# A change to a kernel

A Trainium2 kernel in raw Bass. Each change is traced through the code before it is run; then its result is given, and at the end why.

## The inputs

From the reference program:

~~~python
kernel_name = 'mk_seq_postln_d1_jaxref_r8_56b916'
_drawn_inputs = setup_inputs
def setup_inputs(seed: int=0):
    np.random.seed(seed)
    _w = jnp.asarray
    def _L0_attn_setup():
        import jax, jax.numpy as jnp
        import numpy as np
        D_MODEL = 256
        N_QUERY = 4
        N_HEAD = 8
        D_HEAD = D_MODEL // (N_QUERY * N_HEAD)
        D_KV = D_HEAD * N_HEAD
        BATCH, SEQ = (2, 256)
        key = jax.random.key(seed)
        ks = jax.random.split(key, 5)
        w_scale = 1.0 / np.sqrt(D_MODEL).astype(np.float32)
        x = jax.random.normal(ks[0], (BATCH, SEQ, D_MODEL), jnp.float32)
        Wq = jax.random.normal(ks[1], (D_MODEL, D_MODEL), jnp.float32) * w_scale
        Wk = jax.random.normal(ks[2], (D_KV, D_MODEL), jnp.float32) * w_scale
        Wv = jax.random.normal(ks[3], (D_KV, D_MODEL), jnp.float32) * w_scale
        memory = jax.random.normal(ks[4], (D_KV, D_KV), jnp.float32) * 0.02
        memory_norm = jnp.ones((D_KV, 1), jnp.float32)
        memory_weight = jnp.ones((1,), jnp.float32)
        return dict(x=x, Wq=Wq, Wk=Wk, Wv=Wv, memory=memory, memory_norm=memory_norm, memory_weight=memory_weight)
    _L0_attn_in = _L0_attn_setup()
    def _L0_ffn_setup():
        import jax, jax.numpy as jnp
        import numpy as np
        D_MODEL = 256
        D_EXPERT = 1024
        EPS = 1e-08
        def ternary_quant(w):
            scale = jnp.mean(jnp.abs(w)) + EPS
            q = jnp.clip(jnp.round(w / scale), -1.0, 1.0) * scale
            return w + jax.lax.stop_gradient(q - w)
        key = jax.random.key(seed)
        k_x, k_up, k_gate, k_down = jax.random.split(key, 4)
        std_in = 1.0 / np.sqrt(D_MODEL)
        std_exp = 1.0 / np.sqrt(D_EXPERT)
        return {'x': jax.random.normal(k_x, (4, 256, D_MODEL), dtype=jnp.float32), 'W_up': jax.random.normal(k_up, (D_EXPERT, D_MODEL), dtype=jnp.float32) * std_in, 'W_gate': jax.random.normal(k_gate, (D_EXPERT, D_MODEL), dtype=jnp.float32) * std_in, 'W_down': jax.random.normal(k_down, (D_MODEL, D_EXPERT), dtype=jnp.float32) * std_exp}
    _L0_ffn_in = _L0_ffn_setup()
    _d = {'L0_attn_x': _L0_attn_in['x'], 'L0_attn_Wq': _L0_attn_in['Wq'], 'L0_attn_Wk': _L0_attn_in['Wk'], 'L0_attn_Wv': _L0_attn_in['Wv'], 'L0_attn_memory': _L0_attn_in['memory'], 'L0_attn_memory_norm': _L0_attn_in['memory_norm'], 'L0_attn_memory_weight': _L0_attn_in['memory_weight'], 'L0_ffn_W_up': _L0_ffn_in['W_up'], 'L0_ffn_W_gate': _L0_ffn_in['W_gate'], 'L0_ffn_W_down': _L0_ffn_in['W_down']}
    _x0 = _d['L0_attn_x']
    _d['L0_attn_x'] = jax.random.normal(jax.random.fold_in(jax.random.key(seed), 1), (2, 1024, 256), dtype=_x0.dtype)
    del _x0
    return _d
def setup_inputs(seed=0):
    import zlib
    import numpy as np
    out = dict(_drawn_inputs(seed))
    spreads = {'L0_attn_memory_norm': (1.0, 0.2)}
    factors = {}
    for name, (base, spread) in spreads.items():
        noise = np.random.default_rng([zlib.crc32(name.encode()), seed]).standard_normal(out[name].shape)
        drawn = base * np.exp(spread * noise) if base else spread * noise
        out[name] = jnp.asarray(drawn.astype(out[name].dtype))
    for name, factor in factors.items():
        out[name] = (out[name] * factor).astype(out[name].dtype)
    return out
~~~

## The kernel

This version passes the check below. Parts that the changes do not touch are left out, as marked.

~~~python
from contextlib import ExitStack
import concourse.bass as bass
from concourse import mybir
F32 = mybir.dt.float32
BF16 = mybir.dt.bfloat16
FP16 = mybir.dt.float16
ALU = mybir.AluOpType
ACT = mybir.ActivationFunctionType
AX = mybir.AxisListType
P = 128
BATCH, SEQ, DM = 2, 1024, 256
NQ, NH, DH = 4, 8, 8
DKV = NH * DH
DE = 1024
SCALE = float(1.0 / (DH ** 0.5))
LN_EPS = 1e-5
Q_EPS = 1e-8
PIECES = 3
HALF = 512
CHUNKS = BATCH * SEQ // HALF
TPC = HALF // P
KC = DM // P
PROD_ROWS = PIECES * PIECES * DH
MAX_ROW = 96
ROWS = MAX_ROW + PIECES
TB = SEQ // P
HG = 4
ITERS = (SEQ // HALF) * NQ
QUADS = 4 * ITERS
TILES = TB * HG
PAIRS = HG * TPC
PSLOTS = 16
VW = 32
ER = DE // P
CONSTS = 9
FINE = 2.0 ** -11
def attention_ffn_kernel(nc, x, Wq, Wk, Wv, memory, memory_norm, memory_weight, W_up, W_gate, W_down, out):
    with ExitStack() as ctx:
        def sb(name, shape, dt=F32):
            return ctx.enter_context(nc.sbuf_tensor(name, shape, dt))
        def sem(name):
            return ctx.enter_context(nc.semaphore(name))
# ... lines 43 to 51 left out
        ones = sb("ones", [P, P])
# ... lines 53 to 59 left out
        WT = sb("WT", [P, KC, 3 * P])
        memd = sb("memd", [P, 130])
        pcs = [sb(f"pcs{j}", [P, PIECES, HALF], BF16) for j in range(3)]
        rest = [sb(f"rest{j}", [P, HALF]) for j in range(3)]
# ... lines 64 to 71 left out
        wsum = sb("wsum", [P, 3])
        wscale = sb("wscale", [P, 3, 3])
# ... lines 74 to 88 left out
        ps = ctx.enter_context(nc.psum_tensor("ps", [P, 8, HALF], F32))
        DOWN_BANKS = (6, 7)
        ACC, MISC_SLOT, SEL0 = 7, 20, 64
        MISC = 4 + MISC_SLOT % 3
        def x_bank(ch, kc):
            return kc if ch < 2 else 4 + kc
        def proj_bank(ch, j):
            return ((2, 3, 4, 5), (6, 7, 4, 5), (6, 7, 5, 4), (6, 7, 5, 4))[ch][j]
        def mem_bank(ch, st):
            return st % 2 if ch < 2 else 4 + st % 2
        def slot_of(t):
            return t + (t >= MISC_SLOT)
        qd = nc.dram_tensor("q_pieces", (PIECES, BATCH, ITERS, DKV, HALF), BF16, kind="Internal").ap()
        kd = nc.dram_tensor("k_pieces", (PIECES, BATCH, DKV, SEQ), BF16, kind="Internal").ap()
# ... lines 103 to 105 left out
        ident_ready, const_ready = sem("ident_ready"), sem("const_ready")
# ... lines 107 to 109 left out
        rest_done, mid_done, lo_done = sem("rest_done"), sem("mid_done"), sem("lo_done")
        neg_done, exp_done, em_done, sig_done = sem("neg_done"), sem("exp_done"), sem("em_done"), sem("sig_done")
        pc_out = [sem(f"pc_out{j}") for j in range(3)]
        mem_ready, mem_scaled, xr_done = sem("mem_ready"), sem("mem_scaled"), sem("xr_done")
        w_step, rm_step = sem("w_step"), sem("rm_step")
        kop_in = [sem(f"kop_in{b}") for b in range(BATCH)]
        qop_in = [sem(f"qop_in{c}") for c in range(4)]
        mrow_in = [sem(f"mrow_in{c}") for c in range(4)]
        score_a, max_done = sem("score_a"), sem("max_done")
        split_step, mt_ready, mt_copied = sem("split_step"), sem("mt_ready"), sem("mt_copied")
        score_b, prob_done, pv_done = sem("score_b"), sem("prob_done"), sem("pv_done")
        acc_saved, sel_ready, rden_done, sel_used = sem("acc_saved"), sem("sel_ready"), sem("rden_done"), sem("sel_used")
        f_in, fsum_done, fsum_all, fscale_step = sem("f_in"), sem("fsum_done"), sem("fsum_all"), sem("fscale_step")
        f_in2, tern_step = sem("f_in2"), sem("tern_step")
        tt_ready, tt_copied, fine_done = sem("tt_ready"), sem("tt_copied"), sem("fine_done")
# ... lines 125 to 133 left out
        def fraw_to(w):
            return fraw[:, :].rearrange("p (c e) -> p c e", c=KC) if w == 2 else fraw[:, :]
        def at(i, c, k):
            return i + (c + k) // 4, (c + k) % 4
        def is_last(i):
            return isinstance(i, int) and i == ITERS - 1
        def chunk(g):
            b, hs = g % 2, g // 2
            return b, hs, slice(TB * b + TPC * hs, TB * b + TPC * (hs + 1))
        def zbank(g, kc):
            return (2 if g == 0 else 4) + kc
        def is_first(i, c):
            return isinstance(i, int) and 4 * i + c == 0
        def exists(i, c, k):
            return not isinstance(i, int) or 4 * i + c + k < QUADS
        def all_quads(eng, quad):
            for c in range(4):
                quad(0, c)
            with eng.Fori(1, ITERS - 1) as i:
                for c in range(4):
                    quad(i, c)
            for c in range(4):
                quad(ITERS - 1, c)
        block = ctx.enter_context(nc.Block())
        @block.sync
        def _(sp):
            sp.dma_start(wraw[:, 0:2, :], Wq.rearrange("(c p) d -> p c d", p=P)).then_inc(w_in, 16)
            sp.dma_start(wraw[0:DKV, 2, :], Wk).then_inc(w_in, 16)
            sp.dma_start(wraw[DKV:P, 2, :], Wv).then_inc(w_in, 16)
            for ch in range(CHUNKS):
                sp.dma_start(xr[:, TPC * ch:TPC * (ch + 1), :], x_t[:, TPC * ch:TPC * (ch + 1), :]).then_inc(x_in[ch], 16)
            sp.wait_ge(memd_zero, 1)
            for k in range(2):
                sp.dma_start(memd[DKV * k:DKV * (k + 1), DKV * k:DKV * (k + 1)], memory).then_inc(mem_in, 16)
                sp.dma_start(memd[DKV * k:DKV * (k + 1), P + k:P + k + 1], memory_norm).then_inc(mem_in, 16)
            sp.dma_start(w1[:, 0:1], memory_weight.rearrange("(o n) -> o n", o=1).broadcast_to([P, 1])).then_inc(mw_in, 16)
            def load_qop(i, c):
                b, hg = c // 2, c % 2
                for a in range(PIECES):
                    src = qd[a, b, i, hg * HG * DH:(hg + 1) * HG * DH, :].rearrange("(h d) s -> d h s", d=DH)
                    for k in range(PIECES):
                        r = DH * (PIECES * a + k)
                        sp.dma_start(qop[r:r + DH, c, :, :], src).then_inc(qop_in[c], 16)
            for ch in range(CHUNKS):
                b, hs = ch // 2, ch % 2
                for j in range(3):
                    sp.wait_ge(lo_done, 3 * ch + j + 1)
                    if j < 2:
                        dst = qd[:, b, hs * NQ + 2 * j:hs * NQ + 2 * j + 2].rearrange("a n f s -> (n f) a s")
                        sp.dma_start(dst, pcs[j][:, :, :]).then_inc(pc_out[j], 16)
                    else:
                        dst = kd[:, b, :, hs * HALF:(hs + 1) * HALF].rearrange("a f s -> f a s")
                        sp.dma_start(dst, pcs[2][0:DKV, :, :]).then_inc(pc_out[j], 16)
                if ch == 0:
                    sp.wait_ge(zero_rows, 2)
# ... lines 189 to 202 left out
            for j in range(2):
                sp.wait_ge(pc_out[j], 16 * CHUNKS)
            def move_max(i, c):
                sp.wait_ge(mt_copied, 4 * i + c + 1)
                for a in range(PIECES):
                    sp.dma_start(qop[MAX_ROW + a:MAX_ROW + a + 1, c, :, :].rearrange("o h s -> o (h s)"),
                                 mrow[PAIRS * a:PAIRS * (a + 1), c % 2, :]).then_inc(mrow_in[c], 16)
            def quad(i, c):
                if exists(i, c, 3):
                    if not is_first(i, c):
                        sp.wait_ge(score_b, TILES * (4 * i + c))
                    load_qop(*at(i, c, 3))
                if exists(i, c, 1):
                    move_max(*at(i, c, 1))
            move_max(0, 0)
            all_quads(sp, quad)
            for g in range(CHUNKS):
                b, _, tiles = chunk(g)
                sp.wait_ge(yout_done, TPC * (g + 1))
                sp.dma_start(out_t[:, tiles, :], yout[:, b, :, :]).then_inc(out_done[b], 16)
            for b in range(BATCH):
                sp.wait_ge(out_done[b], 16 * (SEQ // HALF))
        @block.gpsimd
        def _(pool):
            pool.memset(identf[:, :], 0.0).then_inc(ident_ready, 1)
            pool.wait_ge(ident_ready, 1)
            pool.affine_select(out=identf[:, :], in_=identf[:, :], compare_op=ALU.not_equal, fill=1.0,
                               base=0, pattern=[[-1, P]], channel_multiplier=1).then_inc(ident_ready, 1)
            pool.wait_ge(ident_ready, 2)
            pool.memset(memd[:, :], 0.0).then_inc(memd_zero, 1)
            pool.tensor_copy(identb[:, :], identf[:, :]).then_inc(const_ready, 1)
            pool.memset(vop[:, :, :, :, :], 0.0).then_inc(const_ready, 1)
            pool.wait_ge(const_ready, 2)
            pool.memset(vop[:, :, :, :, DH:DH + 1], 1.0).then_inc(const_ready, 1)
            pool.memset(ones[:, :], 1.0).then_inc(const_ready, 1)
            pool.memset(negexp[:, :], -0.5).then_inc(const_ready, 1)
            pool.memset(mpc[:, :, :], 0.0).then_inc(const_ready, 1)
            pool.memset(zeros[:, :], 0.0).then_inc(const_ready, 1)
            pool.memset(coarse[:, :], 1.0 / FINE).then_inc(const_ready, 1)
            pool.wait_ge(const_ready, CONSTS - 1)
            pool.memset(kop[MAX_ROW:ROWS, :, :, :], 1.0).then_inc(const_ready, 1)
            pool.wait_ge(const_ready, CONSTS)
            def add_mem(ch):
                for st in range(TPC):
                    n = TPC * ch + st
                    pool.wait_ge(mem_scaled, n + 1)
                    pool.tensor_tensor(xr[:, n, :], xr[:, n, :], amem[:, n % 2, :], ALU.add).then_inc(xr_done, 1)
            for ch in range(CHUNKS):
                for j in range(3):
                    np_ = P if j < 2 else DKV
                    pool.wait_ge(mid_done, 3 * ch + j + 1)
                    pool.tensor_tensor(pcs[j][0:np_, 2, :], rest[j][0:np_, :], pcs[j][0:np_, 1, :], ALU.subtract).then_inc(lo_done, 1)
                if ch == 1:
                    add_mem(0)
                    add_mem(1)
                if ch > 1:
                    add_mem(ch)
            def split_max(i, c):
                q = 4 * i + c
                if not (isinstance(i, int) and q < 2):
                    pool.wait_ge(mt_ready, q - 1)
                pool.wait_ge(max_done, PAIRS * (q + 1))
                m, pc = mx[:, c % 2, :], mpc[:, c % 2, :]
                pool.tensor_tensor(pc[:, 0:PAIRS], m, zeros[:, :], ALU.add).then_inc(split_step, 1)
                pool.wait_ge(split_step, 4 * q + 1)
                pool.tensor_tensor(mrest[:, :], m, pc[:, 0:PAIRS], ALU.subtract).then_inc(split_step, 1)
                pool.wait_ge(split_step, 4 * q + 2)
                pool.tensor_tensor(pc[:, PAIRS:2 * PAIRS], mrest[:, :], zeros[:, :], ALU.add).then_inc(split_step, 1)
                pool.wait_ge(split_step, 4 * q + 3)
                pool.tensor_tensor(pc[:, 2 * PAIRS:3 * PAIRS], mrest[:, :], pc[:, PAIRS:2 * PAIRS], ALU.subtract).then_inc(split_step, 1)
            def ternary(w, part):
                if part == 0:
                    pool.wait_ge(f_in2, 16 * (w + 1))
                    pool.tensor_scalar(tneg[:, :], fraw[:, :], wscale[:, w, 2:3], None, ALU.is_lt).then_inc(tern_step, 1)
                    pool.tensor_scalar(tern[:, w, :], fraw[:, :], wscale[:, w, 1:2], None, ALU.is_gt).then_inc(tern_step, 1)
                else:
                    pool.wait_ge(tern_step, 3 * w + 2)
                    pool.tensor_tensor(tern[:, w, :], tern[:, w, :], tneg[:, :], ALU.subtract).then_inc(tern_step, 1)
                    pool.wait_ge(tern_step, 3 * w + 3)
            def quad(i, c):
                if exists(i, c, 1):
                    split_max(*at(i, c, 1))
                if isinstance(i, int) and i == 0:
                    if c == 0:
                        pool.wait_ge(fscale_step, 3)
                    ternary(c // 2, c % 2)
                if is_last(i) and c < 2:
                    ternary(2, c)
            split_max(0, 0)
            all_quads(pool, quad)
            def rsqrt(n):
                pool.wait_ge(var_done, n + 1)
                pool.tensor_tensor(rstd[:, :], rstd[:, :], negexp[:, 0:TPC], ALU.pow).then_inc(rstd_done, 1)
            def low_pieces(g):
                for kc in range(KC):
                    pool.wait_ge(zrest_done, KC * g + kc + 1)
                    pool.tensor_tensor(zp[:, g % 2, 1, kc, :], zc[:, kc, :], coarse[:, :].broadcast_to([P, HALF]), ALU.mult).then_inc(zp_done, 1)
            rsqrt(0)
            rsqrt(1)
            low_pieces(0)
            rsqrt(2)
            rsqrt(3)
            low_pieces(1)
            for g in range(CHUNKS):
                rsqrt(CHUNKS + g)
                if g + 2 < CHUNKS:
                    low_pieces(g + 2)
        @block.scalar
        def _(act):
            act.dma_start(fraw_to(0), f_dram[0]).then_inc(f_in, 16)
            for kc in range(KC):
                act.wait_ge(wt_ready, kc + 1)
                nc.scalar.activation(WT[:, kc, :], ps[:, kc, 0:3 * P], ACT.Copy).then_inc(wt_copied, 1)
            def copy_x(ch):
                for kc in range(KC):
                    act.wait_ge(xt_ready, KC * ch + kc + 1)
                    if ch >= 2:
                        act.wait_ge(proj_ready, 4 * (ch - 1))
                    nc.scalar.activation(xT[:, kc, ch % 2, :], ps[:, x_bank(ch, kc), :], ACT.Copy).then_inc(xt_copied, 1)
            def sum_weight(w):
                act.wait_ge(f_in, 16 * (w + 1))
                nc.scalar.activation(tern[:, w, :], fraw[:, :], ACT.Abs, accum_out=wsum[:, w:w + 1]).then_inc(fsum_done, 1)
                act.wait_ge(fsum_done, w + 1)
                if w < 2:
                    act.dma_start(fraw_to(w + 1), f_dram[w + 1]).then_inc(f_in, 16)
            copy_x(0)
            for ch in range(CHUNKS):
                b, hs = ch // 2, ch % 2
                for j in range(3):
                    np_ = P if j < 2 else DKV
                    act.wait_ge(proj_ready, 4 * ch + j + 1)
                    if ch:
                        act.wait_ge(pc_out[j], 16 * ch)
                    nc.scalar.activation(pcs[j][0:np_, 0, :], ps[0:np_, proj_bank(ch, j), :], ACT.Copy).then_inc(hi_done, 1)
                if ch == 0:
                    copy_x(1)
                for j in range(3):
                    np_ = P if j < 2 else DKV
                    act.wait_ge(rest_done, 3 * ch + j + 1)
                    nc.scalar.activation(pcs[j][0:np_, 1, :], rest[j][0:np_, :], ACT.Copy).then_inc(mid_done, 1)
                act.wait_ge(proj_ready, 4 * ch + 4)
                act.wait_ge(const_ready, CONSTS)
                nc.scalar.activation(vop[:, b, hs * TPC:(hs + 1) * TPC, :, 0:DH],
                                     ps[:, proj_bank(ch, 3), 0:TPC * DKV].rearrange("p (t h d) -> p t h d", t=TPC, h=NH),
                                     ACT.Copy).then_inc(v_done, 1)
                for j in range(2):
# ... lines 349 to 362 left out
            def high_pieces(g):
                for kc in range(KC):
                    act.wait_ge(zt_ready, KC * g + kc + 1)
                    if g >= 2:
                        act.wait_ge(gate_ready, ER * (g - 1))
                    nc.scalar.activation(zp[:, g % 2, 0, kc, :], ps[:, zbank(g, kc), :], ACT.Copy).then_inc(zhi_done, 1)
            def save_acc(i, c):
                q = 4 * i + c
                act.wait_ge(pv_done, TILES * (q + 1))
                if not (isinstance(i, int) and q < 2):
                    act.wait_ge(sel_ready, q - 1)
                nc.scalar.activation(acc_sb[:, c % 2, :], ps[:, ACC, :], ACT.Copy).then_inc(acc_saved, 1)
# ... lines 375 to 391 left out
            save_acc(ITERS - 1, 3)
            for g in range(CHUNKS):
                if g:
                    high_pieces(g)
                for r in range(ER):
# ... lines 397 to 399 left out
                    nc.scalar.activation(silu[r % 2][:, :], ps[:, r % 2, :], ACT.Silu,
                                         scale=wscale[:, 0, 0:1]).then_inc(silu_done, 1)
        @block.vector
        def _(dve):
# ... lines 404 to 406 left out
            def memory_weight_sigmoid():
                dve.wait_ge(w_step, 1)
                v.tensor_scalar(w1[:, 1:2], w1[:, 1:2], 1.0, None, ALU.add).then_inc(w_step, 1)
                dve.wait_ge(w_step, 2)
                v.reciprocal(w1[:, 2:3], w1[:, 1:2]).then_inc(w_step, 1)
                dve.wait_ge(w_step, 3)
                v.tensor_scalar(w1[:, 3:4], w1[:, 2:3], -1.0, 1.0, ALU.mult, ALU.add).then_inc(w_step, 1)
            def scale_mem(ch, st):
                n = TPC * ch + st
                num = ps[:, mem_bank(ch, st), 0:260].rearrange("p (f c) -> p f c", f=2)
                dve.wait_ge(mem_ready, n + 1)
                rm = rmem[:, n % 2, :].rearrange("p (f m) -> p f m", f=2)
                v.reciprocal(rm, num[:, :, P:P + 2]).then_inc(rm_step, 1)
                dve.wait_ge(rm_step, 2 * n + 1)
                v.tensor_scalar(rmem[:, n % 2, :], rmem[:, n % 2, :], w1[:, 2:3], None, ALU.mult).then_inc(rm_step, 1)
                dve.wait_ge(rm_step, 2 * n + 2)
                if n >= 2:
                    dve.wait_ge(xr_done, n - 1)
                v.tensor_tensor(amem[:, n % 2, :].rearrange("p (f m k) -> p f m k", f=2, m=2),
                                num[:, :, 0:P].rearrange("p f (m k) -> p f m k", m=2),
                                rm.unsqueeze(3).broadcast_to([P, 2, 2, DKV]), ALU.mult).then_inc(mem_scaled, 1)
            def take_rest(ch, j):
                np_ = P if j < 2 else DKV
                dve.wait_ge(hi_done, 3 * ch + j + 1)
                if ch:
                    dve.wait_ge(lo_done, 3 * (ch - 1) + j + 1)
                v.tensor_tensor(rest[j][0:np_, :], ps[0:np_, proj_bank(ch, j), :], pcs[j][0:np_, 0, :], ALU.subtract).then_inc(rest_done, 1)
            def elu(ch):
                for j in range(2):
                    dve.wait_ge(exp_done, 2 * ch + j + 1)
                    v.tensor_scalar(elu_e[j][:, :], elu_e[j][:, :], -1.0, None, ALU.add).then_inc(em_done, 1)
                for j in range(2):
                    dve.wait_ge(em_done, 2 * ch + j + 1)
                    v.scalar_tensor_tensor(out=sig[j][:, :], in0=ps[:, proj_bank(ch, j), :], scalar=0.0, in1=elu_e[j][:, :],
                                           op0=ALU.max, op1=ALU.add).then_inc(sig_done, 1)
            def take_max(i, c, pairs):
                q = 4 * i + c
                for p in pairs:
                    dve.wait_ge(score_a, PAIRS * q + p + 1)
                    if p == 0 and not (isinstance(i, int) and q < 2):
                        dve.wait_ge(split_step, 4 * (q - 1))
                    v.tensor_reduce(mx[:, c % 2, p:p + 1], ps[:, 2 * (p % 2):2 * (p % 2) + 2, :],
                                    AX.XY, ALU.max, negate=True).then_inc(max_done, 1)
            def copy_mt(i, c):
                q = 4 * i + c
                dve.wait_ge(mt_ready, q + 1)
                if not (isinstance(i, int) and q < 2):
                    if isinstance(i, int) and i == 0:
                        dve.wait_ge(mrow_in[(c - 2) % 4], 16 * PIECES)
                    elif c >= 2:
                        dve.wait_ge(mrow_in[c - 2], 16 * PIECES * (i + 1))
                    else:
                        dve.wait_ge(mrow_in[c + 2], 16 * PIECES * i)
                v.tensor_copy(mrow[:, c % 2, :], ps[0:PIECES * PAIRS, MISC, 0:P // 2].bitcast(BF16)).then_inc(mt_copied, 1)
            def normalize(i, c):
                q = 4 * i + c
                sel = ps[:, MISC, SEL0:SEL0 + TPC * HG * 9].rearrange("p (t h w) -> p t h w", t=TPC, h=HG)
                dve.wait_ge(sel_ready, q + 1)
                v.reciprocal(rden[:, :, :], sel[:, :, :, DH]).then_inc(rden_done, 1)
                dve.wait_ge(rden_done, q + 1)
                v.tensor_tensor(attn[:, i, c // 2, :, HG * DH * (c % 2):HG * DH * (c % 2 + 1)].rearrange("p t (h d) -> p t h d", h=HG),
                                sel[:, :, :, 0:DH], rden[:, :, :].unsqueeze(3).broadcast_to([P, TPC, HG, DH]),
                                ALU.mult).then_inc(sel_used, 1)
            def quad(i, c):
                split = MISC_SLOT // 2 - HG * TPC // 2
                if exists(i, c, 1):
                    take_max(*at(i, c, 1), range(PAIRS // 2, PAIRS))
                if exists(i, c, 2):
                    take_max(*at(i, c, 2), range(0, split))
                if exists(i, c, 1):
                    copy_mt(*at(i, c, 1))
                if not is_first(i, c):
                    normalize(*at(i, c, -1))
                if exists(i, c, 2):
                    take_max(*at(i, c, 2), range(split, PAIRS // 2))
                if is_last(i) and c == 2:
                    copy_weights(0, 4)
# ... lines 484 to 489 left out
            def copy_weights(k, n):
                for k in range(k, k + n):
                    dve.wait_ge(tt_ready, k + 1)
                    dst = upT[:, k // 2, k % 2, :] if k < 4 else downT[:, 4 * (k - 4):4 * (k - 3), :].rearrange("p r d -> p (r d)")
                    v.tensor_copy(dst, ps[:, k % 4, :].bitcast(BF16)).then_inc(tt_copied, 1)
                    if k < 4:
                        dve.wait_ge(tt_copied, k + 1)
                        v.tensor_scalar(upT_fine[:, k // 2, k % 2, :], dst, FINE, None, ALU.mult).then_inc(fine_done, 1)
            def layer_norm(n, y, dst, done):
                for st in range(TPC):
                    v.bn_stats(stat[:, st, :], y[:, st, :]).then_inc(stat_done, 1)
                dve.wait_ge(stat_done, 8 * n + 4)
                for st in range(TPC):
                    v.bn_aggr(mv[:, st, :], stat[:, st, :]).then_inc(stat_done, 1)
                dve.wait_ge(stat_done, 8 * n + 8)
                v.tensor_scalar(rstd[:, :], mv[:, :, 1], LN_EPS, None, ALU.add).then_inc(var_done, 1)
                dve.wait_ge(rstd_done, n + 1)
                for st in range(TPC):
                    v.tensor_scalar(dst[:, st, :], y[:, st, :], mv[:, st, 0:1], rstd[:, st:st + 1],
                                    ALU.subtract, ALU.mult).then_inc(done, 1)
            def norm_attention(g):
                b, hs, tiles = chunk(g)
                y = xr[:, tiles, :]
                dve.wait_ge(sel_used, (30, 30, 31, QUADS)[g])
                for st in range(TPC):
                    yt = y[:, st, :].rearrange("p (n k) -> p n k", n=NQ)
                    v.scalar_tensor_tensor(out=yt, in0=attn[:, NQ * hs:NQ * (hs + 1), b, st, :], scalar=w1[:, 3:4], in1=yt,
                                           op0=ALU.mult, op1=ALU.add).then_inc(y_done, 1)
                dve.wait_ge(y_done, TPC * (g + 1))
                layer_norm(g, y, y, z_done)
            def rest_pieces(g):
                for kc in range(KC):
                    dve.wait_ge(zhi_done, KC * g + kc + 1)
                    if g:
                        dve.wait_ge(zp_done, KC * g)
                    v.tensor_tensor(zc[:, kc, :], ps[:, zbank(g, kc), :], zp[:, g % 2, 0, kc, :], ALU.subtract).then_inc(zrest_done, 1)
            def make_hidden(g):
                for r in range(ER):
                    dve.wait_ge(gate_ready, ER * g + r + 1)
                    dve.wait_ge(silu_done, ER * g + r + 1)
                    v.scalar_tensor_tensor(out=hidden[:, ER * (g % 2) + r, :], in0=ps[:, 2 + r % 2, :], scalar=wscale[:, 1, 0:1],
                                           in1=silu[r % 2][:, :], op0=ALU.mult, op1=ALU.mult).then_inc(hid_done, 1)
            def add_down(g):
                _, _, tiles = chunk(g)
                for h in range(2):
                    dve.wait_ge(down_ready, 2 * g + h + 1)
                    zh = xr[:, tiles, :][:, 2 * h:2 * h + 2, :]
                    v.scalar_tensor_tensor(out=zh, in0=ps[:, DOWN_BANKS[h], :].rearrange("p (t d) -> p t d", t=2),
                                           scalar=wscale[:, 2, 0:1], in1=zh,
                                           op0=ALU.mult, op1=ALU.add).then_inc(y2_done, 1)
            def norm_out(g):
                b, _, tiles = chunk(g)
                dve.wait_ge(y2_done, 2 * (g + 1))
                if g >= 2:
                    dve.wait_ge(out_done[b], 16)
                layer_norm(CHUNKS + g, xr[:, tiles, :], yout[:, b, :, :], yout_done)
            for j in range(3):
                take_rest(0, j)
            elu(0)
            for j in range(3):
                take_rest(1, j)
            memory_weight_sigmoid()
            for st in range(TPC):
                scale_mem(0, st)
            elu(1)
            for st in range(TPC):
                scale_mem(1, st)
            for j in range(3):
                take_rest(2, j)
            take_max(0, 0, range(0, 5))
            elu(2)
            take_max(0, 0, range(5, 6))
            for st in range(TPC):
                take_max(0, 0, [6 + st])
                scale_mem(2, st)
            take_max(0, 0, range(10, 13))
            for j in range(3):
                take_max(0, 0, [13 + j])
                take_rest(3, j)
            take_max(0, 1, range(0, 3))
            elu(3)
            take_max(0, 1, [3])
            for st in range(TPC):
                take_max(0, 1, [4 + st])
                scale_mem(3, st)
            copy_mt(0, 0)
            dve.wait_ge(fsum_all, 1)
            v.tensor_scalar(wscale[:, :, 0], ps[:, MISC, 0:3], 1.0 / (DE * DM), Q_EPS, ALU.mult, ALU.add).then_inc(fscale_step, 1)
            dve.wait_ge(fscale_step, 1)
            v.tensor_scalar(wscale[:, :, 1], wscale[:, :, 0], 0.5, None, ALU.mult).then_inc(fscale_step, 1)
            v.tensor_scalar(wscale[:, :, 2], wscale[:, :, 0], -0.5, None, ALU.mult).then_inc(fscale_step, 1)
            all_quads(dve, quad)
            make_hidden(0)
            normalize(ITERS - 1, 3)
            norm_attention(3)
            rest_pieces(1)
            for g in range(CHUNKS):
                add_down(g)
                if g + 1 < CHUNKS:
                    make_hidden(g + 1)
                norm_out(g)
                if g + 2 < CHUNKS:
                    rest_pieces(g + 2)
        @block.tensor
        def _(pe):
            pe.wait_ge(ident_ready, 2)
            pe.wait_ge(w_in, 48)
            for kc in range(KC):
                for f in range(3):
                    last = pe.transpose(ps[:, kc, P * f:P * (f + 1)], wraw[:, f, P * kc:P * (kc + 1)], identf[:, :])
                last.then_inc(wt_ready, 1)
            def read_memory(ch, st):
                n = TPC * ch + st
                if st == 0:
                    pe.wait_ge(mem_in, 64)
                    pe.wait_ge(sig_done, 2 * ch + 2)
                if n == 2 * TPC:
                    pe.wait_ge(rest_done, 3 * ch + 3)
                    pe.wait_ge(v_done, ch + 1)
                elif n == 3 * TPC:
                    pe.wait_ge(rest_done, 3 * ch + 3)
                    pe.wait_ge(v_done, ch + 1)
                elif n >= 2:
                    pe.wait_ge(mem_scaled, n - 1)
                for f in range(2):
                    last = pe.matmul(ps[:, mem_bank(ch, st), 130 * f:130 * (f + 1)], sig[f][:, P * st:P * (st + 1)],
                                     memd[:, :], start=True, stop=True)
                last.then_inc(mem_ready, 1)
            def turn_x(ch, kc):
                pe.wait_ge(x_in[ch], 16)
                if ch == 0:
                    pe.wait_ge(wt_copied, kc + 1)
                elif ch == 1:
                    pe.wait_ge(xt_copied, kc + 1)
                elif ch == 2:
                    pe.wait_ge(rest_done, 3 * ch)
                    pe.wait_ge(v_done, ch)
                else:
                    pe.wait_ge(mem_scaled, TPC * ch)
                for st in range(TPC):
                    last = pe.transpose(ps[:, x_bank(ch, kc), P * st:P * (st + 1)], xr[:, TPC * ch + st, P * kc:P * (kc + 1)], identf[:, :])
                last.then_inc(xt_ready, 1)
            def project(ch, j):
                np_ = P if j < 2 else DKV
                if j == 0:
                    pe.wait_ge(xt_copied, KC * (ch + 1))
                if j < 2 and ch >= 2:
                    pe.wait_ge(sig_done, 2 * (ch - 1) + j + 1)
                if j == 2 and ch == 1:
                    pe.wait_ge(rest_done, 3)
                for kc in range(KC):
                    last = pe.matmul(ps[0:np_, proj_bank(ch, j), :], WT[:, kc, P * j:P * j + np_], xT[:, kc, ch % 2, :],
                                     start=(kc == 0), stop=(kc == KC - 1))
                last.then_inc(proj_ready, 1)
            def project_v(ch):
                if ch == 1:
                    pe.wait_ge(v_done, 1)
                for st in range(TPC):
                    for kc in range(KC):
                        last = pe.matmul(ps[:, proj_bank(ch, 3), DKV * st:DKV * (st + 1)], xT[:, kc, ch % 2, P * st:P * (st + 1)],
                                         WT[:, kc, 2 * P + DKV:3 * P], start=(kc == 0), stop=(kc == KC - 1))
                last.then_inc(proj_ready, 1)
            def max_scores(i, c, pairs):
                q, b, hg = 4 * i + c, c // 2, c % 2
                for p in pairs:
                    j, st = p // TPC, p % TPC
                    if p == 0:
                        pe.wait_ge(qop_in[c], 16 * PIECES * PIECES * (i + 1))
                        if isinstance(i, int) and i == 0 and c % 2 == 0:
                            pe.wait_ge(kop_in[b], 16 * PIECES * PIECES)
                    if not (is_first(i, c) and p < 2):
                        pe.wait_ge(max_done, PAIRS * q + p - 1)
                    for half in range(2):
                        last = pe.matmul(ps[:, 2 * (p % 2) + half, :], qop[0:MAX_ROW, c, j, P * st:P * (st + 1)],
                                         kop[0:MAX_ROW, b, HG * hg + j, HALF * half:HALF * (half + 1)], start=True, stop=True)
                    last.then_inc(score_a, 1)
            def turn_max(i, c):
                q = 4 * i + c
                pe.wait_ge(split_step, 4 * (q + 1))
                pe.transpose(ps[:, MISC, 0:P // 2].bitcast(BF16), mpc[:, c % 2, :], identb[:, :]).then_inc(mt_ready, 1)
            def misc_read(i, c):
                if exists(i, c, 1):
                    pe.wait_ge(mt_copied, 4 * i + c + 2)
                if not is_first(i, c):
                    pe.wait_ge(sel_used, 4 * i + c)
            def scores(i, c, t):
                q, b, hg, tb, j = 4 * i + c, c // 2, c % 2, t // HG, t % HG
                if t == 0:
                    pe.wait_ge(mrow_in[c], 16 * PIECES * (i + 1))
                before = slot_of(t) - 3
                if before == MISC_SLOT:
                    misc_read(i, c)
                elif before >= 0 or not is_first(i, c):
                    pe.wait_ge(prob_done, TILES * q + before + 1 - (before > MISC_SLOT))
                pe.matmul(ps[:, 4 + slot_of(t) % 3, :], kop[0:ROWS, b, HG * hg + j, P * tb:P * (tb + 1)],
                          qop[0:ROWS, c, j, :], start=True, stop=True).then_inc(score_b, 1)
            def times_v(i, c, tb):
                q, b, hg = 4 * i + c, c // 2, c % 2
                if tb == 0:
                    pe.wait_ge(acc_saved, q)
                for j in range(HG):
                    t = HG * tb + j
                    pe.wait_ge(prob_done, TILES * q + t + 1)
                    pe.matmul(ps[VW * j:VW * (j + 1), ACC, :], vop[:, b, tb, HG * hg + j, :], prob[:, t % PSLOTS, :],
                              start=(tb == 0), stop=(tb == TB - 1)).then_inc(pv_done, 1)
            def select(i, c):
                q = 4 * i + c
                pe.wait_ge(acc_saved, q + 1)
                pick = identf[:, :].rearrange("p (h r) -> p h r", h=HG)[:, :, 0:DH + 1]
                for st in range(TPC):
                    last = pe.matmul(ps[:, MISC, SEL0 + 36 * st:SEL0 + 36 * (st + 1)], acc_sb[:, c % 2, P * st:P * (st + 1)], pick,
                                     start=True, stop=True)
                last.then_inc(sel_ready, 1)
            def quad(i, c):
                for tb in range(TB):
                    if HG * tb == MISC_SLOT:
# ... lines 706 to 708 left out
                        if exists(i, c, 1):
                            turn_max(*at(i, c, 1))
                    ahead, first = (1, PAIRS // 2 + 2 * tb) if tb < TB // 2 else (2, 2 * tb - TB)
                    scores(i, c, HG * tb)
                    if exists(i, c, ahead):
                        max_scores(*at(i, c, ahead), [first])
                    scores(i, c, HG * tb + 1)
                    scores(i, c, HG * tb + 2)
                    if exists(i, c, ahead):
                        max_scores(*at(i, c, ahead), [first + 1])
                    scores(i, c, HG * tb + 3)
                    if is_last(i) and c == 2 and tb in (4, 6):
# ... lines 721 to 729 left out
            def turn_up_gate(w):
                pe.wait_ge(tern_step, 9)
                pe.wait_ge(max_done, PAIRS * QUADS)
                for kc in range(KC):
                    for r in range(ER):
                        last = pe.transpose(ps[:, KC * w + kc, :].bitcast(BF16)[:, P * r:P * (r + 1)],
                                            tern[:, w, DM * r + P * kc:DM * r + P * (kc + 1)], identb[:, :])
                    last.then_inc(tt_ready, 1)
            def turn_down():
                pe.wait_ge(tt_copied, 2)
                tdown = tern[:, 2, :].rearrange("p (k e r) -> p k e r", k=KC, r=ER)
                for h in range(2):
                    for r in range(4):
                        for kc in range(KC):
                            last = pe.transpose(ps[:, h, :].bitcast(BF16)[:, DM * r + P * kc:DM * r + P * (kc + 1)],
                                                tdown[:, kc, :, 4 * h + r], identb[:, :])
                    last.then_inc(tt_ready, 1)
            def turn_rows(g):
                _, _, tiles = chunk(g)
                pe.wait_ge(z_done, TPC * (g + 1))
                if g == 0:
                    pe.wait_ge(tt_copied, 4)
                elif g > 1:
                    pe.wait_ge(zrest_done, KC * g)
                for kc in range(KC):
                    for st in range(TPC):
                        last = pe.transpose(ps[:, zbank(g, kc), P * st:P * (st + 1)],
                                            xr[:, tiles, :][:, st, P * kc:P * (kc + 1)], identf[:, :])
                    last.then_inc(zt_ready, 1)
            def up_gate(g):
                pe.wait_ge(zp_done, KC * (g + 1))
                if g == 0:
                    pe.wait_ge(fine_done, 4)
                    pe.wait_ge(tt_copied, 6)
                for r in range(ER):
                    if ER * g + r >= 2:
                        pe.wait_ge(hid_done, ER * g + r - 1)
                    for w, ready in ((0, up_ready), (1, gate_ready)):
                        for kc in range(KC):
                            for e, wt in ((0, upT), (1, upT_fine)):
                                last = pe.matmul(ps[:, 2 * w + r % 2, :], wt[:, w, kc, P * r:P * (r + 1)], zp[:, g % 2, e, kc, :],
                                                 start=(kc == 0 and e == 0), stop=(kc == KC - 1 and e == 1))
                        last.then_inc(ready, 1)
            def down(g):
                pe.wait_ge(hid_done, ER * (g + 1))
                if g:
                    pe.wait_ge(y2_done, 2 * g)
                else:
                    pe.wait_ge(sel_used, QUADS)
                    pe.wait_ge(acc_saved, QUADS)
                for st in range(TPC):
                    for r in range(ER):
                        last = pe.matmul(ps[:, DOWN_BANKS[st // 2], DM * (st % 2):DM * (st % 2 + 1)],
                                         hidden[:, ER * (g % 2) + r, P * st:P * (st + 1)], downT[:, r, :],
                                         start=(r == 0), stop=(r == ER - 1))
                    if st % 2:
                        last.then_inc(down_ready, 1)
            for ch in range(2):
                for kc in range(KC):
                    turn_x(ch, kc)
                for j in range(3):
                    project(ch, j)
                project_v(ch)
            for st in range(TPC):
                read_memory(0, st)
            for kc in range(KC):
                turn_x(2, kc)
            for st in range(TPC):
                read_memory(1, st)
            for j in range(3):
                project(2, j)
            project_v(2)
            pe.wait_ge(mem_scaled, 2 * TPC)
            max_scores(0, 0, range(0, 6))
            for st in range(TPC):
                max_scores(0, 0, [6 + st])
                read_memory(2, st)
            for kc in range(KC):
                max_scores(0, 0, [10 + kc])
                turn_x(3, kc)
            for j in range(3):
                max_scores(0, 0, [12 + j])
                project(3, j)
            max_scores(0, 0, [15])
            project_v(3)
            max_scores(0, 1, range(0, 4))
            for st in range(TPC):
                max_scores(0, 1, [4 + st])
                read_memory(3, st)
            pe.wait_ge(mem_scaled, TPC * CHUNKS)
            pe.wait_ge(const_ready, CONSTS)
            turn_max(0, 0)
            pe.wait_ge(fsum_done, 3)
            pe.wait_ge(mt_copied, 1)
            pe.matmul(ps[:, MISC, 0:3], ones[:, :], wsum[:, :], start=True, stop=True).then_inc(fsum_all, 1)
            pe.wait_ge(fscale_step, 1)
            all_quads(pe, quad)
            times_v(ITERS - 1, 3, TB - 1)
            pe.wait_ge(prob_done, TILES * QUADS)
            up_gate(0)
            select(ITERS - 1, 3)
            for g in range(CHUNKS):
                if g + 1 < CHUNKS:
                    turn_rows(g + 1)
                down(g)
                if g + 1 < CHUNKS:
                    up_gate(g + 1)
_INS = ["L0_attn_x", "L0_attn_Wq", "L0_attn_Wk", "L0_attn_Wv", "L0_attn_memory", "L0_attn_memory_norm",
        "L0_attn_memory_weight", "L0_ffn_W_up", "L0_ffn_W_gate", "L0_ffn_W_down"]
def kernel(**inputs):
    import numpy as _np
    import concourse.bacc as _bacc
    from concourse import mybir as _mybir
    from concourse.bass_utils import run_bass_kernel_spmd as _run
    nc = _bacc.Bacc("TRN2", target_bir_lowering=False, num_devices=1)
    arrays, args = {}, []
    for name in _INS:
        a = _np.ascontiguousarray(inputs[name])
        arrays[f"in_{name}"] = a
        args.append(nc.dram_tensor(f"in_{name}", a.shape, _mybir.dt.from_np(a.dtype), kind="ExternalInput").ap())
    args.append(nc.dram_tensor("out_0", (2, 1024, 256), _mybir.dt.float32, kind="ExternalOutput").ap())
    attention_ffn_kernel(nc, *args)
    r = _run(nc, [arrays], core_ids=[0])
    return r.results[0]["out_0"]
~~~

## The check

Each version is built for the chip and then run in the instruction-level simulator with its race detector on. The run must end, and the outputs must be finite and agree with the reference within bounds. A version can fail by a data race, a semaphore race, a deadlock, NaN or inf, wrong values, a read of memory that it has not written, or a refusal by the build. The simulator fills memory that was never written with NaN and refuses most reads of bytes that still belong to an earlier tile.

## Change 1, to the kernel above

~~~diff
--- before.py
+++ after.py
@@ -247,16 +247,6 @@
                     n = TPC * ch + st
                     pool.wait_ge(mem_scaled, n + 1)
                     pool.tensor_tensor(xr[:, n, :], xr[:, n, :], amem[:, n % 2, :], ALU.add).then_inc(xr_done, 1)
-            for ch in range(CHUNKS):
-                for j in range(3):
-                    np_ = P if j < 2 else DKV
-                    pool.wait_ge(mid_done, 3 * ch + j + 1)
-                    pool.tensor_tensor(pcs[j][0:np_, 2, :], rest[j][0:np_, :], pcs[j][0:np_, 1, :], ALU.subtract).then_inc(lo_done, 1)
-                if ch == 1:
-                    add_mem(0)
-                    add_mem(1)
-                if ch > 1:
-                    add_mem(ch)
             def split_max(i, c):
                 q = 4 * i + c
                 if not (isinstance(i, int) and q < 2):
@@ -270,6 +260,18 @@
                 pool.tensor_tensor(pc[:, PAIRS:2 * PAIRS], mrest[:, :], zeros[:, :], ALU.add).then_inc(split_step, 1)
                 pool.wait_ge(split_step, 4 * q + 3)
                 pool.tensor_tensor(pc[:, 2 * PAIRS:3 * PAIRS], mrest[:, :], pc[:, PAIRS:2 * PAIRS], ALU.subtract).then_inc(split_step, 1)
+            for ch in range(CHUNKS):
+                for j in range(3):
+                    np_ = P if j < 2 else DKV
+                    pool.wait_ge(mid_done, 3 * ch + j + 1)
+                    pool.tensor_tensor(pcs[j][0:np_, 2, :], rest[j][0:np_, :], pcs[j][0:np_, 1, :], ALU.subtract).then_inc(lo_done, 1)
+                if ch == 1:
+                    add_mem(0)
+                    add_mem(1)
+                if ch == 3:
+                    split_max(0, 0)
+                if ch > 1:
+                    add_mem(ch)
             def ternary(w, part):
                 if part == 0:
                     pool.wait_ge(f_in2, 16 * (w + 1))
@@ -288,7 +290,6 @@
                     ternary(c // 2, c % 2)
                 if is_last(i) and c < 2:
                     ternary(2, c)
-            split_max(0, 0)
             all_quads(pool, quad)
             def rsqrt(n):
                 pool.wait_ge(var_done, n + 1)
@@ -554,11 +555,13 @@
             elu(1)
             for st in range(TPC):
                 scale_mem(1, st)
+            take_max(0, 0, [0])
             for j in range(3):
+                take_max(0, 0, [1 + j])
                 take_rest(2, j)
-            take_max(0, 0, range(0, 5))
+            take_max(0, 0, [4])
             elu(2)
-            take_max(0, 0, range(5, 6))
+            take_max(0, 0, [5])
             for st in range(TPC):
                 take_max(0, 0, [6 + st])
                 scale_mem(2, st)
@@ -572,9 +575,11 @@
             for st in range(TPC):
                 take_max(0, 1, [4 + st])
                 scale_mem(3, st)
-            copy_mt(0, 0)
-            dve.wait_ge(fsum_all, 1)
-            v.tensor_scalar(wscale[:, :, 0], ps[:, MISC, 0:3], 1.0 / (DE * DM), Q_EPS, ALU.mult, ALU.add).then_inc(fscale_step, 1)
+                if st == 1:
+                    dve.wait_ge(fsum_all, 1)
+                    v.tensor_scalar(wscale[:, :, 0], ps[:, MISC, 0:3], 1.0 / (DE * DM), Q_EPS, ALU.mult, ALU.add).then_inc(fscale_step, 1)
+                if st == 2:
+                    copy_mt(0, 0)
             dve.wait_ge(fscale_step, 1)
             v.tensor_scalar(wscale[:, :, 1], wscale[:, :, 0], 0.5, None, ALU.mult).then_inc(fscale_step, 1)
             v.tensor_scalar(wscale[:, :, 2], wscale[:, :, 0], -0.5, None, ALU.mult).then_inc(fscale_step, 1)
@@ -796,11 +801,13 @@
                 turn_x(2, kc)
             for st in range(TPC):
                 read_memory(1, st)
+            pe.wait_ge(mem_scaled, 2 * TPC)
+            max_scores(0, 0, [0, 1])
             for j in range(3):
                 project(2, j)
+                max_scores(0, 0, [2 + j])
             project_v(2)
-            pe.wait_ge(mem_scaled, 2 * TPC)
-            max_scores(0, 0, range(0, 6))
+            max_scores(0, 0, [5])
             for st in range(TPC):
                 max_scores(0, 0, [6 + st])
                 read_memory(2, st)
@@ -816,13 +823,15 @@
             for st in range(TPC):
                 max_scores(0, 1, [4 + st])
                 read_memory(3, st)
+                if st == 1:
+                    pe.wait_ge(const_ready, CONSTS)
+                    pe.wait_ge(fsum_done, 3)
+                    pe.matmul(ps[:, MISC, 0:3], ones[:, :], wsum[:, :], start=True, stop=True).then_inc(fsum_all, 1)
+                if st == 2:
+                    pe.wait_ge(fscale_step, 1)
+                    turn_max(0, 0)
+            pe.wait_ge(mt_copied, 1)
             pe.wait_ge(mem_scaled, TPC * CHUNKS)
-            pe.wait_ge(const_ready, CONSTS)
-            turn_max(0, 0)
-            pe.wait_ge(fsum_done, 3)
-            pe.wait_ge(mt_copied, 1)
-            pe.matmul(ps[:, MISC, 0:3], ones[:, :], wsum[:, :], start=True, stop=True).then_inc(fsum_all, 1)
-            pe.wait_ge(fscale_step, 1)
             all_quads(pe, quad)
             times_v(ITERS - 1, 3, TB - 1)
             pe.wait_ge(prob_done, TILES * QUADS)
~~~

### Trace

1. Hunks in order.
 - Pool: `split_max(0, 0)` moves from before `all_quads` into the chunk loop at ch == 3, between the lo pieces and `add_mem(3)`. It touches mx, mpc, mrest and split_step.
 - DVE: `take_max(0, 0, ...)` pairs 0 to 4 are spread around `take_rest(2, j)`, with pairs 4 and 5 around `elu(2)`. It touches banks 0-3 and max_done.
 - DVE: the wscale column 0 instruction moves after `scale_mem(3, 1)`, and `copy_mt(0, 0)` after `scale_mem(3, 2)`. It touches bank MISC, fsum_all, fscale_step, mt_ready and mt_copied.
 - PE: the wait `mem_scaled, 2 * TPC` and score pairs 0 to 4 move in front of and between the `project(2, j)` calls.
 - PE: the wsum matmul moves after `read_memory(3, 1)`, and `turn_max(0, 0)` after `read_memory(3, 2)`, so their order in MISC is swapped. The wait on mt_copied 1 now follows the loop.

2. Banks. MISC = 4 + 20 % 3 = 6. `max_scores` uses banks 0,1 for even pairs and 2,3 for odd ones. `proj_bank(2)` = 6,7,4,5; `proj_bank(3)` = 6,7,5,4; `mem_bank` is 0,1 for chunks 0 and 1, then 4,5. `x_bank(2)` and `x_bank(3)` are 4,5.

3. Can the earlier score pairs 0 and 1 overwrite something still being read? Banks 0,1 last held memory reads for chunks 0 and 1; `pe.wait_ge(mem_scaled, 2 * TPC)` = 8 moves along and stands before the pairs. Banks 2,3 last held chunk 0's q projections. `elu(0)` is their last DVE reader, and `read_memory(0, 0)` waited for sig_done 2. ACT's hi copy precedes the rest on DVE, and its exp precedes em_done and the sig instruction. Nothing is left reading these banks.

4. Are the operands there? Pair 0 still carries the waits `qop_in[c]` for 144 and `kop_in[b]` for 144. kop for batch 0 needs chunks 0 and 1 only, and qop (0, 0) needs chunk 0. The SP lines issuing these first loads are left out. The printed dependencies need no chunk-2 projection, so nothing printed turns the earlier wait into a cycle.

5. Interleaving of PE and DVE around chunk 2. PE: pairs 0,1, P0, 2, P1, 3, P2, 4, V, 5. DVE: 0, 1, R0, 2, R1, 3, R2, 4, elu(2), 5. Pair p needs max_done p - 1.
 - Pair 2 needs 1: DVE's pair 0, which needs no projection.
 - Pair 3 needs 2: DVE's pair 1, which stands before R0.
 - Pair 4 needs 3: DVE's pair 2, behind R0, which needs P0 through hi_done 7. P0 is earlier on PE.
 - Pair 5 needs 4: behind R1, which needs P1.
 - Pair 6 needs 5: behind R2, which needs P2.
 ACT issues its three hi copies before waiting on rest_done, so R0 gets its hi_done without R2. R0 to R2 also need lo_done 4 to 6, which pool issues before `add_mem(0)`. The v copy needs proj_ready 12, behind pair 4 only. `elu(2)` comes before DVE's pair 5; PE pair 6 needs only pair 4, and pair 7 needs max_done 6, reached after elu. The order drains. Pairs taken are 0, 1 to 3, 4, 5, each once on both engines.

6. Does the early wait for mem_scaled 8 block? `scale_mem(1, 3)` is n = 7 and needs xr_done 6. Pool gives it in `add_mem(0)` and `add_mem(1)` at ch == 1, ahead of any chunk-2 lo piece. No chunk-2 projection lies on that path.

7. Pool's `split_max(0, 0)` at ch == 3. It waits for max_done 16. DVE takes pair 15 just before `take_rest(3, 2)`, and pool has already waited for mid_done 12, which follows that rest. The wait is met before it is reached. mpc and zeros were filled before `pool.wait_ge(const_ready, CONSTS)`. Its inner waits are split_step 1, 2, 3, each on its own predecessor. mx half 0 is not rewritten until q = 2, where DVE waits for split_step 4. In `quad(0, 0)`, `split_max(0, 1)` still starts at split_step 4 and waits for 5 to 7.

8. Is `add_mem(3)` behind the split a hazard? `scale_mem(3, 0)` needs xr_done 11 and `scale_mem(3, 1)` needs 12, both from `add_mem(2)`. `scale_mem(3, 2)`, n = 14, needs 13, after the split; the split needs only max_done 16, already reached. Pool then adds n = 12 on mem_scaled 13. No circle.

9. The wsum matmul in bank 6 at st == 1. Bank 6 last held chunk 3's j = 0 projection. `read_memory(3, 0)` waits for sig_done 8, rest_done 12 and v_done 4, so hi, rest, Relu and sig reads of bank 6 are over. `fsum_done` 3 comes from ACT's `sum_weight`, whose call sites are left out; its body needs only fraw DMAs and its own earlier sum. ones is covered by const_ready.

10. Then `turn_max(0, 0)` overwrites columns 0 to 63 of bank 6, where the sums lie. `pe.wait_ge(fscale_step, 1)` directly before it means DVE's read of `ps[:, MISC, 0:3]` has completed. DVE issues that read after `scale_mem(3, 1)`, whose input PE wrote before the wsum matmul. split_step 4 is pool's step above. mt_ready then releases `copy_mt(0, 0)`, after `scale_mem(3, 2)`, which PE's `read_memory(3, 2)` feeds before turn_max.

11. Deadlock at that tail? PE: pair 4, M0, 5, M1, sum, 6, M2, fscale wait, turn, 7, M3. DVE: 4, S0, 5, S1, wscale, 6, S2, copy_mt, 7, S3. Pair 6 needs max_done 21, DVE's pair 4; M2 needs mem_scaled 13, S0; pair 7 needs 22, pair 5; M3 needs 14, S1. All lie before the copies. DVE's wscale needs only the sum matmul, and copy_mt needs only turn. No wait points forward.

12. Next users of bank 6 in `quad(0, 0)`: `scores` t = 2 has slot 2, bank 6, with before = -1 and is_first, so it has no wait of its own. `pe.wait_ge(mt_copied, 1)` remains before `all_quads`. Banks 4 and 5 are covered by the retained mem_scaled 16. The dropped late fscale_step wait was met earlier on the same PE queue.

13. wscale columns 1 and 2 are still preceded by DVE's wait for fscale_step 1, giving 3 for pool. SP's `move_max(0, 0)` waits for mt_copied 1, merely sent sooner. The Trainium skill's PSUM page warns that engines in one bank and quadrant must be semaphore-ordered; in bank 6 the chain is sig_done 8, fsum_all, fscale_step, mt_ready, mt_copied, with no gap. Accumulation is safe too: the sum uses start=True and the transpose overwrites.

14. Weighing. No fault was found in the printed lines. The riskiest access is the transpose over the weight sums in bank 6, closed by `pe.wait_ge(fscale_step, 1)` before `turn_max(0, 0)`. The remaining uncertainty is the unprinted SP order for kop of batch 0 and the place of `sum_weight`; a hang there would come first if those loads waited on chunk 2. The forecast is a pass.

Verdict before the run: it passes the check (chance of passing: 88 in 100).

### Result

The version passed the check.

## Why change 1 passed

A near version deadlocked:

~~~text
DeadlockException: Deadlock detected!
simulate(): machine quiescent with 44 timeline(s) still parked — deadlock:
  core 0 I-142: parked on SemWait { wait: SyncWait { sync_type: semaphore, id: 147, ant_name: Some("mt_copied"), wait_mode: sem_ge_imm, wait_value: Some(1), wait_reg: None }, receive_overhead_ns: 0 }
  core 0 I-2734: parked on SemWait { wait: SyncWait { sync_type: semaphore, id: 146, ant_name: Some("mt_ready"), wait_mode: sem_ge_imm, wait_value: Some(1), wait_reg: None }, receive_overhead_ns: 7 }
[cut]
~~~

From that version to this one:

~~~diff
--- before.py
+++ after.py
@@ -248,14 +248,4 @@
                     pool.wait_ge(mem_scaled, n + 1)
                     pool.tensor_tensor(xr[:, n, :], xr[:, n, :], amem[:, n % 2, :], ALU.add).then_inc(xr_done, 1)
-            for ch in range(CHUNKS):
-                for j in range(3):
-                    np_ = P if j < 2 else DKV
-                    pool.wait_ge(mid_done, 3 * ch + j + 1)
-                    pool.tensor_tensor(pcs[j][0:np_, 2, :], rest[j][0:np_, :], pcs[j][0:np_, 1, :], ALU.subtract).then_inc(lo_done, 1)
-                if ch == 1:
-                    add_mem(0)
-                    add_mem(1)
-                if ch > 1:
-                    add_mem(ch)
             def split_max(i, c):
                 q = 4 * i + c
@@ -271,4 +261,16 @@
                 pool.wait_ge(split_step, 4 * q + 3)
                 pool.tensor_tensor(pc[:, 2 * PAIRS:3 * PAIRS], mrest[:, :], pc[:, PAIRS:2 * PAIRS], ALU.subtract).then_inc(split_step, 1)
+            for ch in range(CHUNKS):
+                for j in range(3):
+                    np_ = P if j < 2 else DKV
+                    pool.wait_ge(mid_done, 3 * ch + j + 1)
+                    pool.tensor_tensor(pcs[j][0:np_, 2, :], rest[j][0:np_, :], pcs[j][0:np_, 1, :], ALU.subtract).then_inc(lo_done, 1)
+                if ch == 1:
+                    add_mem(0)
+                    add_mem(1)
+                if ch == 3:
+                    split_max(0, 0)
+                if ch > 1:
+                    add_mem(ch)
             def ternary(w, part):
                 if part == 0:
@@ -289,5 +291,4 @@
                 if is_last(i) and c < 2:
                     ternary(2, c)
-            split_max(0, 0)
             all_quads(pool, quad)
             def rsqrt(n):
~~~

The easiest place to break was Pool's order at `ch == 3`. The new tail has DVE run `copy_mt(0, 0)` after `scale_mem(3, 2)` and before `scale_mem(3, 3)`, and has PE run `turn_max(0, 0)` before `read_memory(3, 3)`. `turn_max` waits for `split_step` 4, which only `split_max(0, 0)` on Pool supplies. The line that keeps this right is `if ch == 3: split_max(0, 0)` ahead of `add_mem(ch)`. The split needs only `max_done` 16, already reached by DVE's pair 15 before `take_rest(3, 2)`.

The near version kept the split after the whole chunk loop. There the last trip of `add_mem(3)`, n = 15, waits for `mem_scaled` 16, which only `scale_mem(3, 3)` gives. DVE could not reach that: it stood in `copy_mt` waiting for `mt_ready` 1, PE for `split_step` 4, Pool for `mem_scaled` 16. I-2734, parked on `mt_ready` 1, fits `copy_mt(0, 0)`. I-142, on `mt_copied` 1, is likely SP's `move_max(0, 0)`, held as a consequence. The Pool and PE waits are not among the printed lines; they follow from the code.

The rule comes from the code: each queue meets its waits in order, so a producer must not stand behind a wait on its own consumer. The older kernel had `copy_mt` after all of `scale_mem(3, ...)`, so the late split was harmless there.

The trace in hindsight. The forecast was right. Step 2 has one false entry: the code's `proj_bank` gives 6,7,5,4 for chunk 2, as for chunk 3, not 6,7,4,5. The slip is harmless, because the moved score pairs use banks 0 to 3 and the moved sum and transpose use bank 6. Steps 7, 8 and 11 decided it: the split waits for `max_done` 16, met before Pool arrives, and stands ahead of `add_mem(3)`. Step 8 tests the `xr_done` side (13 for n = 14) and `mem_scaled` 13 for Pool's n = 12; the near version's circle runs through `mem_scaled` 16, wanted by Pool's n = 15, which step 8 does not name, though its placement of the split closes it. Step 11 lists PE and DVE without Pool. Steps 4 and 9 rested on left-out lines, the SP loads of `kop` and the call sites of `sum_weight`; the pass settles that neither hangs in the simulator. A chip run is not run.

To carry over. When a consumer such as `copy_mt` is moved ahead of later work on its queue, follow its producers back through every queue and check that none stands behind a wait, such as `mem_scaled` 16, that only that later work can satisfy.
